# A change to a kernel

A Trainium2 kernel in raw Bass. Each change is traced through the code before it is run; then its result is given, and at the end why.

## The inputs

From the reference program:

~~~python
kernel_name = 'mk_xattn_ffn_d1_seqx_r8_5c5219'
~~~

The reference program's inputs, by name, type and shape:

~~~text
x: float32 [1, 1024, 128]
ctx_1024: float32 [1, 6404, 128]
mask_BxS2_bf1: bool [1, 6404]
L0_xattn_Wq: float32 [128, 1024]
L0_xattn_Wk: float32 [128, 256]
L0_xattn_Wv: float32 [128, 256]
L0_xattn_Wo: float32 [1024, 128]
L0_xattn_rel_pos_bias: float32 [16, 384]
L0_ffn_weight: float32 [128, 128]
L0_ffn_aux_weight1: float32 [128, 128]
L0_ffn_aux_weight2: float32 [128, 128]
L0_ffn_bias: float32 [128]
~~~

## The kernel

This version passes the check below. Parts that the changes do not touch are left out, as marked.

~~~python
from contextlib import ExitStack
import concourse.bass as bass
from concourse import mybir
ALU = mybir.AluOpType
ACT = mybir.ActivationFunctionType
AX = mybir.AxisListType
F32 = mybir.dt.float32
F32R = mybir.dt.float32r
BF16 = mybir.dt.bfloat16
F16 = mybir.dt.float16
I32 = mybir.dt.int32
U8 = mybir.dt.uint8
P = 128
ROWS = 1024
KEYS = 6404
DM = 128
HEADS = 16
GROUPS = 4
REP = HEADS // GROUPS
D = 64
CLIP = 383
ALL_TILES = -(-KEYS // 256) * 2
KEYS_PAD = ALL_TILES * P
PAD_TILES = ALL_TILES - KEYS // P
TILES = -(-KEYS // P)
KEY_ITEMS = ALL_TILES // 2
QUERY_ITEMS = ROWS // P * 2
RING = 4
SPARE_PARTS = 6
assert TILES * P % SPARE_PARTS == 0 and 2 * SPARE_PARTS <= QUERY_ITEMS
FIRST_TILES = 12
TABLE_TILES = (slice(0, FIRST_TILES), slice(FIRST_TILES, ALL_TILES))
VALUES_AT = {}
for _v in range(KEY_ITEMS):
    VALUES_AT.setdefault(1 + _v * (QUERY_ITEMS - 1) // KEY_ITEMS, []).append(_v)
UNIT = 512
HALVES = ROWS // UNIT
BLOCKS = UNIT // P
VCOLS = 2 * D + 1
ONES = 2 * D
MASKED = -1.0e9
PEN = float(2 ** 30)
ROW_NEGMAX_HI, ROW_PEN, ROW_NEGMAX_LO = 64, 65, 96
EPS = 1e-5
PIECE = 512
PIECES = -(-KEYS // PIECE)
SEEKS = BLOCKS * PIECES
LOAD = 2 * PIECE
LOADS = -(-KEYS // LOAD)
LOAD_TILES = LOAD // P
FIRST_PIECE = 3
A_BUFS = 3
S_BUFS = 3
P_BUFS = 6
STEPS = HALVES * TILES
assert STEPS % S_BUFS == 0 and STEPS % P_BUFS == 0
LAG = 5
def piece_width(c):
    return min(PIECE, KEYS - c * PIECE)
def any_near(low, keys, rows):
    return low + keys - 1 + rows - 1 > ROWS - 1 - CLIP and low < ROWS - 1 + CLIP
def near_pair(half, r, c):
    return any_near(c * PIECE + half * UNIT + r * P, piece_width(c), 2 * P)
BAND = [[t for t in range(TILES) if any_near(t * P + u * UNIT, P, UNIT)] for u in range(HALVES)]
BAND_PER_HEAD = sum(map(len, BAND))
PIECE_ORDER = [(FIRST_PIECE + c) % PIECES for c in range(PIECES)]
LOAD_ORDER = list(dict.fromkeys(c // 2 for c in PIECE_ORDER))
ORDER = [(pair * 2 + b, c) for pair in range(BLOCKS // 2) for c in PIECE_ORDER for b in range(2)]
NEAR = [[i for i, (r, c) in enumerate(ORDER) if i % 2 and near_pair(u, r - 1, c)] for u in range(HALVES)]
NEAR_PER_HEAD = sum(map(len, NEAR))
JOINS = BLOCKS // 2 * (PIECES - 1)
TABLE = max([t * P + u * UNIT + UNIT for u in range(HALVES) for t in BAND[u]]
            + [ORDER[i][1] * PIECE + ORDER[i][0] * P + u * UNIT + PIECE for u in range(HALVES) for i in NEAR[u]])
SHIFT = 15
QUIET = range(11, 20)
QUIET_PACE = 1.0
SEEK_AT = {}
_pace = [QUIET_PACE if j in QUIET else 1.0 for j in range(TILES)]
for _i in range(SEEKS):
    _step = next(j for j in range(TILES) if sum(_pace[:j + 1]) > _i * sum(_pace) / SEEKS)
    SEEK_AT.setdefault(_step, []).append(_i)
FOLDS = 3
AFTER_STEPS = FOLDS + 4
ROW_STEP = TILES + 7
TURN = TILES - SHIFT
assert STEPS % 2 == 0 and TURN % 2 == 0
ROW_PLACE = min(SEEK_AT[ROW_STEP - TILES])
ROUND_STEPS = (5, 7)
assert all(min(i for i in near) > max(SEEK_AT[ROUND_STEPS[-1] + 1]) for near in NEAR)
POOL_STEPS = [0, 2, 4, 6, 8, 50, 52, 54, 56]
LOW = []
for _s in range(0, STEPS, 2):
    LOW += [(_s, 1), (_s + 1, 1)] if _s in POOL_STEPS else [(_s, 2)]
LOW_DVE = [f for f, n in LOW if f not in POOL_STEPS]
FAR_STEP = SHIFT
def attention(nc, ins, out):
    outer = ExitStack()
    with outer:
        scr = {"k": nc.dram_tensor("k_scr", [2, GROUPS * D, KEYS_PAD], F32, kind="Internal").ap(),
               "q": nc.dram_tensor("q_scr", [2, HEADS * D, ROWS], F32, kind="Internal").ap(),
               "v": nc.dram_tensor("v_scr", [GROUPS, P, ALL_TILES * VCOLS], F16, kind="Internal").ap()}
        v_scale = outer.enter_context(nc.sbuf_tensor("v_scale", [P, 1], F32))
        keys = Keys(nc, outer)
        project(nc, ins, scr, v_scale, keys)
        attn = outer.enter_context(nc.sbuf_tensor("attn", [P, ROWS // P, HEADS * D], F32))
        den = outer.enter_context(nc.sbuf_tensor("den", [P, ROWS // P, HEADS], F32))
        attend(nc, ins, scr, v_scale, keys, attn, den)
        finish(nc, ins, attn, den, out)
class Keys:
    def __init__(self, nc, ctx):
        kcols = TILES * P
        self.hilo = ctx.enter_context(nc.sbuf_tensor("k_hilo", [P, kcols], F32R))
        self.high = ctx.enter_context(nc.sbuf_tensor("k_high", [P, kcols], F32R))
        self.seek = ctx.enter_context(nc.sbuf_tensor("k_seek", [P, kcols], F32R))
        self.s_seek = [ctx.enter_context(nc.semaphore(f"a_ks{c}")) for c in range(LOADS)]
        self.s_scores = [ctx.enter_context(nc.semaphore(f"a_k{c}")) for c in range(LOADS)]
    def cols(self, c):
        return slice(c * LOAD, min((c + 1) * LOAD, TILES * P))
    def load_seek(self, sp, scr, g, c):
        sp.dma_start(self.seek[0:D, self.cols(c)].bitcast(F32), scr["k"][0, bass.ds(g * D, D), self.cols(c)]
                     ).then_inc(self.s_seek[c], 16)
    def load_scores(self, sp, scr, g, c):
        for part, to in enumerate((self.hilo[0:D, self.cols(c)], self.hilo[D:P, self.cols(c)])):
            sp.dma_start(to.bitcast(F32), scr["k"][part, bass.ds(g * D, D), self.cols(c)]
                         ).then_inc(self.s_scores[c], 16)
        sp.dma_start(self.high[0:D, self.cols(c)].bitcast(F32), scr["k"][0, bass.ds(g * D, D), self.cols(c)]
                     ).then_inc(self.s_scores[c], 16)
def layer_norm(dve, act, x, xc, sq, st, s_dve, s_act, base_dve, base_act, factor, role):
    mean, var, sd, rs = (st[:, i, :] for i in range(4))
    wide = x.shape
    if role == "act":
        act.wait_ge(s_dve, base_dve + 6)
        act.activation(sd, var, ACT.Sqrt).then_inc(s_act, 1)
        return
    dve.tensor_reduce(mean, x, AX.X, ALU.add).then_inc(s_dve, 1)
    dve.wait_ge(s_dve, base_dve + 1)
    dve.tensor_scalar(mean, mean, -1.0 / DM, None, ALU.mult).then_inc(s_dve, 1)
    dve.wait_ge(s_dve, base_dve + 2)
    dve.tensor_tensor(xc, x, mean.unsqueeze(2).to_broadcast(wide), ALU.add).then_inc(s_dve, 1)
    dve.wait_ge(s_dve, base_dve + 3)
    dve.tensor_tensor(sq, xc, xc, ALU.mult).then_inc(s_dve, 1)
    dve.wait_ge(s_dve, base_dve + 4)
    dve.tensor_reduce(var, sq, AX.X, ALU.add).then_inc(s_dve, 1)
    dve.wait_ge(s_dve, base_dve + 5)
    dve.tensor_scalar(var, var, 1.0 / DM, EPS, ALU.mult, ALU.add).then_inc(s_dve, 1)
    dve.wait_ge(s_act, base_act + 1)
    dve.reciprocal(rs, sd).then_inc(s_dve, 1)
    dve.wait_ge(s_dve, base_dve + 7)
    dve.tensor_scalar(rs, rs, factor, None, ALU.mult).then_inc(s_dve, 1)
    dve.wait_ge(s_dve, base_dve + 8)
    dve.tensor_tensor(xc, xc, rs.unsqueeze(2).to_broadcast(wide), ALU.mult).then_inc(s_dve, 1)
def project(nc, ins, scr, v_scale, keys):
    with ExitStack() as ctx:
        def sb(name, shape, dt):
            return ctx.enter_context(nc.sbuf_tensor(name, shape, dt))
        def sem(name):
            return ctx.enter_context(nc.semaphore(name))
        x = sb("x", [P, ROWS // P, DM], F32)
        xc = sb("xc", [P, ROWS // P, DM], F32)
        sq = sb("sq", [P, ROWS // P, DM], F32)
        st = sb("st", [P, 4, ROWS // P], F32)
        xT = sb("xT", [DM, ROWS], F32)
        ident = sb("ident", [P, P], F32)
        wk = sb("wk", [DM, GROUPS * D], F32)
        wv = sb("wv", [DM, GROUPS * D], F32)
        wq = sb("wq", [DM, HEADS * D], F32)
        cos_q = sb("cos_q", [P, ROWS // P, D], F32)
        sin_q = sb("sin_q", [P, ROWS // P, D], F32)
        cos_k = sb("cos_k", [P, ALL_TILES, D], F32)
        sin_k = sb("sin_k", [P, ALL_TILES, D], F32)
        mask_in = sb("mask_in", [P, ALL_TILES], U8)
        maskf = sb("maskf", [P, ALL_TILES], F32)
        valid = sb("valid", [P, PAD_TILES], F32)
        ctxT = sb("ctxT", [DM, RING, 2 * P], F32)
        fresh = sb("fresh", [DM, RING], F32)
        largest = sb("largest", [DM, RING], F32)
        bound = sb("bound", [P, 8], F32)
        ones = sb("ones", [P, P], F32)
        t_cos = sb("t_cos", [P, 2, 512], F32)
        t_sin = sb("t_sin", [P, 2, 512], F32)
        rot = sb("rot", [P, 2, 512], F32)
        parts = sb("parts", [P, RING, 2, 512], F32R)
        vst = sb("vst", [P, RING, GROUPS, 2, VCOLS], F16)
        prod = ctx.enter_context(nc.psum_tensor("prod", [P, 2, 512], F32))
        turned = ctx.enter_context(nc.psum_tensor("turned", [P, 2, 512], F32))
        mask_row = sb("mask_row", [P, TILES * P], U8)
        row_const = sb("p_row_const", [P, 3], F32)
        v_ps = ctx.enter_context(nc.psum_tensor("v_ps", [P, 2, 512], F32))
        x_ps = ctx.enter_context(nc.psum_tensor("x_ps", [P, 2, 4, P], F32))
        s_x = sem("p_x")
        s_mask = sem("p_mask")
        s_w = sem("p_w")
        s_spare = sem("p_spare")
        s_tab = [sem("p_tab0"), sem("p_tab1")]
        s_late = sem("p_late")
        s_ctx = [sem(f"p_ctx{i}") for i in range(RING)]
        s_ln = sem("p_ln")
        s_sqrt = sem("p_sqrt")
        s_xT = sem("p_xT")
        s_xTs = sem("p_xTs")
        s_maskf = sem("p_maskf")
        s_masked = sem("p_masked")
        s_big = sem("p_big")
        s_run = sem("p_run")
        s_bnd = sem("p_bnd")
        s_bmm = sem("p_bmm")
        s_proj = sem("p_proj")
        s_terms = sem("p_terms")
        s_rot = sem("p_rot")
        s_turn = sem("p_turn")
        s_hi = sem("p_hi")
        s_lo = sem("p_lo")
        s_out = [sem(f"p_out{i}") for i in range(RING)]
        s_v = sem("p_v")
        s_vh = sem("p_vh")
        s_vl = sem("p_vl")
        s_ones = sem("p_ones")
        s_vout = [sem(f"p_vout{i}") for i in range(RING)]
        k_dst = scr["k"].rearrange("part (pair p) k -> part p pair k", p=P)
        q_dst = scr["q"].rearrange("part (pair p) k -> part p pair k", p=P)
        def after(eng, sem_, value):
            if not isinstance(value, int) or value > 0:
                eng.wait_ge(sem_, value)
        def through(eng, first, count, early, ahead=0, late=None):
            def step(n, place, turn, with_early=True, with_late=True):
                if with_early:
                    early(n, place, turn)
                if late is not None and with_late:
                    back = place - ahead
                    late(n - ahead, back % RING, turn if back >= 0 else turn - 1)
            start = first + RING + ahead
            loops = (first + count - start) // RING if count > QUERY_ITEMS else 0
            for n in range(first, start):
                step(n, n % RING, n // RING, with_late=n - ahead >= first)
            if loops:
                with eng.Fori(0, loops) as j:
                    for i in range(start, start + RING):
                        step(j * RING + i, i % RING, j + i // RING)
            for n in range(start + loops * RING, first + count + ahead):
                step(n, n % RING, n // RING, with_early=n < first + count)
        def with_values(early, ahead, late, value):
            for n in range(KEY_ITEMS, KEY_ITEMS + QUERY_ITEMS + ahead):
                if n < KEY_ITEMS + QUERY_ITEMS:
                    early(n, n % RING, n // RING)
                if late is not None and n - ahead >= KEY_ITEMS:
                    late(n - ahead, (n - ahead) % RING, (n - ahead) // RING)
                for v in VALUES_AT.get(n - KEY_ITEMS, []):
                    value(KEY_ITEMS + v, (KEY_ITEMS + v) % RING, (KEY_ITEMS + v) // RING)
        block = ctx.enter_context(nc.Block())
        @block.sync
        def _(sp):
            def load_context(n, place, v=None):
                tile = n if v is None else v
                sp.dma_start(ctxT[:, place, :], ins["ctxT"][:, bass.ds(tile * 2 * P, 2 * P)]
                             ).then_inc(s_ctx[place], 16)
            def store(n, place, dst):
                sp.wait_ge(s_lo, n + 1)
                for part in range(2):
                    sp.dma_start(dst(part), parts[:, place, part, :].bitcast(F32).rearrange(
                        "p (a n) -> p a n", n=dst(part).shape[2])).then_inc(s_out[place], 16)
            def load_tables(i):
                tiles = TABLE_TILES[i]
                sp.dma_start(cos_k[:, tiles, :], ins["cos_k"][:, tiles, :]).then_inc(s_tab[i], 16)
                sp.dma_start(sin_k[:, tiles, :], ins["sin_k"][:, tiles, :]).then_inc(s_tab[i], 16)
            def load_late():
                for to, name in ((wq[:, :], "wq"), (wv[:, :], "wv"), (cos_q[:, :, :], "cos_q"),
                                 (sin_q[:, :, :], "sin_q"), (valid[:, :], "valid")):
                    sp.dma_start(to, ins[name]).then_inc(s_late, 16)
                sp.dma_start(row_const[:, :], ins["row_const"]).then_inc(s_spare, 16)
                sp.dma_start(mask_row[D:P, :], ins["mask_row"][:, 0:TILES * P].to_broadcast([D, TILES * P])
                             ).then_inc(s_spare, 16)
            def load_keys(n, place, turn):
                i = n - KEY_ITEMS - 1
                if 0 <= i < LOADS:
                    keys.load_seek(sp, scr, 0, LOAD_ORDER[i])
            def key_item(n, place, turn):
                sp.wait_ge(s_proj, n + 1)
                sp.wait_ge(s_big, n + 1)
                if isinstance(n, int) and n + RING >= KEY_ITEMS:
                    load_context(n, place=(n + RING) % RING, v=n + RING - KEY_ITEMS)
                else:
                    load_context(n + RING, place)
                if isinstance(n, int) and n == 0:
                    load_tables(1)
                if isinstance(n, int) and n == RING - 1:
                    load_late()
                store(n, place, lambda part: k_dst[part, :, :, bass.ds(n * 2 * P, 2 * P)])
            def queries(n, place, turn):
                r, half = divmod(n - KEY_ITEMS, 2)
                store(n, place, lambda part: q_dst[part, :, half * 4:(half + 1) * 4, r * P:(r + 1) * P])
            def values(n, place, turn):
                v = n - KEY_ITEMS
                if not isinstance(n, int) or v + RING < KEY_ITEMS:
                    sp.wait_ge(s_v, v + 1)
                    load_context(n, place, v + RING)
                sp.wait_ge(s_vl, v + 1)
                sp.wait_ge(s_ones, 2 if isinstance(n, int) and v == KEY_ITEMS - 1 else 1)
                sp.dma_start(scr["v"].rearrange("g p n -> p g n")[:, :, bass.ds(v * 2 * VCOLS, 2 * VCOLS)],
                             vst[:, place].rearrange("p g t n -> p g (t n)")).then_inc(s_vout[place], 16)
# ... lines 300 to 317 left out
            def project_keys(n, place, turn):
                pe.wait_ge(s_ctx[place], (turn + 1) * 16)
                after(pe, s_terms, n - 1)
                for t in range(2):
                    mm = pe.matmul(prod[:, place % 2, t * 256:(t + 1) * 256], ctxT[:, place, t * P:(t + 1) * P],
                                   wk[:, :], start=True, stop=True)
                mm.then_inc(s_proj, 1)
            def transpose_keys(n, place, turn):
                pe.wait_ge(s_rot, n + 1)
                after(pe, s_lo, n - 1)
                for pair in range(2):
                    for t in range(2):
                        mm = pe.transpose(turned[:, place % 2, (pair * 2 + t) * P:(pair * 2 + t + 1) * P],
                                          rot[:, place % 2, t * 256 + pair * P:t * 256 + (pair + 1) * P],
                                          ident[:, :])
                mm.then_inc(s_turn, 1)
            def project_queries(n, place, turn):
                r, half = divmod(n - KEY_ITEMS, 2)
                pe.wait_ge(s_terms, n - 1)
                pe.matmul(prod[:, place % 2, :], xT[:, r * P:(r + 1) * P], wq[:, half * 512:(half + 1) * 512],
                          start=True, stop=True).then_inc(s_proj, 1)
            def transpose_queries(n, place, turn):
                pe.wait_ge(s_rot, n + 1)
                pe.wait_ge(s_lo, n - 1)
                for pair in range(4):
                    cols = slice(pair * P, (pair + 1) * P)
                    mm = pe.transpose(turned[:, place % 2, cols], rot[:, place % 2, cols], ident[:, :])
                mm.then_inc(s_turn, 1)
            def project_values(n, place, turn):
                if n == KEY_ITEMS:
                    pe.wait_ge(s_bnd, 9)
                pe.wait_ge(s_ctx[place], (turn + 1) * 16)
                after(pe, s_vl, n - KEY_ITEMS - 1)
                for t in range(2):
                    mm = pe.matmul(v_ps[:, place % 2, t * 256:(t + 1) * 256], ctxT[:, place, t * P:(t + 1) * P],
                                   wv[:, :], start=True, stop=True)
                mm.then_inc(s_v, 1)
# ... lines 355 to 370 left out
                def view(t):
                    if len(shape) == 3:
                        return t.rearrange("p (h n) -> p h n", n=D)
                    return t.rearrange("p (t g n) -> p t g n", g=GROUPS, n=D)
# ... lines 375 to 383 left out
            def mask_tables(i):
                tiles = TABLE_TILES[i]
                dve.wait_ge(s_tab[i], 32)
                for tab in (cos_k, sin_k):
                    dve.tensor_tensor(tab[:, tiles, :], tab[:, tiles, :], maskf[:, tiles].unsqueeze(2).to_broadcast(
                        [P, tiles.stop - tiles.start, D]), ALU.mult).then_inc(s_masked, 1)
                dve.wait_ge(s_masked, 2 * i + 2)
            def take_largest(count, turn):
                dve.wait_ge(s_big, count)
                dve.wait_ge(s_run, turn + 1)
                dve.tensor_tensor(largest[:, :], largest[:, :], fresh[:, :], ALU.max).then_inc(s_run, 1)
            def key_terms(n, place, turn):
                if isinstance(n, int) and 2 * n in (0, FIRST_TILES - 2):
                    mask_tables(min(n, 1))
                tiles = bass.ds(n * 2, 2)
                terms(n, place, [P, 2, GROUPS, D], cos_k[:, tiles, :].unsqueeze(2), sin_k[:, tiles, :].unsqueeze(2))
                dve.wait_ge(s_ctx[place], (turn + 1) * 16)
                if place == 0:
                    dve.wait_ge(s_run, turn + 1)
                dve.tensor_reduce(fresh[:, place:place + 1], ctxT[:, place, :], AX.X, ALU.max,
                                  apply_absolute_value=True).then_inc(s_big, 1)
                if place == RING - 1:
                    take_largest(n + 1, turn)
            def query_terms(n, place, turn):
                r, half = divmod(n - KEY_ITEMS, 2)
                terms(n, place, [P, HEADS // 2, D], cos_q[:, r:r + 1, :], sin_q[:, r:r + 1, :])
            def low(n, place, turn):
                dve.wait_ge(s_hi, n + 1)
                dve.tensor_tensor(parts[:, place, 1, :], turned[:, place % 2, :],
                                  parts[:, place, 0, :].bitcast(F32), ALU.subtract).then_inc(s_lo, 1)
            def value_low(n, place, turn):
                v = n - KEY_ITEMS
                dve.wait_ge(s_vh, v + 1)
                src = v_ps[:, place % 2, :].rearrange("p (t g n) -> p g t n", t=2, n=D)
                dve.tensor_tensor(vst[:, place, :, :, D:2 * D], src, vst[:, place, :, :, 0:D], ALU.subtract
                                  ).then_inc(s_vl, 1)
# ... lines 420 to 454 left out
            def high(n, place, turn):
                act.wait_ge(s_turn, n + 1)
                after(act, s_out[place], turn * 32)
                act.activation(parts[:, place, 0, :], turned[:, place % 2, :], ACT.Copy).then_inc(s_hi, 1)
            def value_high(n, place, turn):
                v = n - KEY_ITEMS
                act.wait_ge(s_v, v + 1)
                before = turn - KEY_ITEMS // RING - (place < KEY_ITEMS % RING)
                after(act, s_vout[place], before * 16)
                src = v_ps[:, place % 2, :].rearrange("p (t g n) -> p g t n", t=2, n=D)
                act.activation(vst[:, place, :, :, 0:D], src, ACT.Copy).then_inc(s_vh, 1)
            def spare_rows(n, place, turn):
                part = n - KEY_ITEMS
                if part < 2 * SPARE_PARTS:
                    to, cols = (keys.seek, keys.high)[part // SPARE_PARTS], TILES * P // SPARE_PARTS
                    cols = slice(part % SPARE_PARTS * cols, (part % SPARE_PARTS + 1) * cols)
                    act.activation(to[D:P, cols], mask_row[D:P, cols], ACT.Identity, scale=row_const[D:P, 0:1],
                                   bias=row_const[D:P, 1:2])
# ... lines 473 to 478 left out
            def rotate(n, place, turn):
                pool.wait_ge(s_terms, n + 1)
                after(pool, s_turn, n - 1)
                pool.tensor_tensor(rot[:, place % 2, :], t_cos[:, place % 2, :], t_sin[:, place % 2, :], ALU.add
                                   ).then_inc(s_rot, 1)
# ... lines 484 to 492 left out
def attend(nc, ins, scr, v_scale, keys, attn, den):
    with ExitStack() as ctx:
        def sb(name, shape, dt):
            return ctx.enter_context(nc.sbuf_tensor(name, shape, dt))
        def sem(name):
            return ctx.enter_context(nc.semaphore(name))
# ... lines 499 to 507 left out
        prob_lo = sb("prob_lo", [P, P_BUFS, UNIT], BF16)
# ... lines 509 to 522 left out
        s_ps = ctx.enter_context(nc.psum_tensor("s_ps", [P, S_BUFS, 512], F32))
        a_ps = ctx.enter_context(nc.psum_tensor("a_ps", [P, A_BUFS, 512], F32))
        o_ps = ctx.enter_context(nc.psum_tensor("o_ps", [P, 2, 512], F32))
# ... lines 526 to 543 left out
        s_exp = sem("a_exp")
        s_lo = sem("a_lo")
        s_plo = sem("a_plo")
# ... lines 547 to 550 left out
        def after(eng, sem_, value):
            if not isinstance(value, int) or value > 0:
                eng.wait_ge(sem_, value)
        def half_of(s):
            return s // TILES, s % TILES
        def ahead(h, s):
            return (h, s + LAG) if s + LAG < STEPS else (h + 1, s + LAG - STEPS)
        def unit(h, u):
            return h * 2 + u
        def read(eng, h, u, i):
            eng.wait_ge(s_copy, unit(h, u) * SEEKS + i + 1)
        def bank(i):
            return (i if i < ROW_PLACE else i + 1) % A_BUFS
        def pair_of(i):
            pair, place = divmod(i // 2, PIECES)
            return pair * (PIECES - 1) + place - 1
# ... lines 567 to 569 left out
            def load_seek_keys(g, loads, searched=None):
                for c in loads:
                    if searched is not None:
                        used = max(i for i, k in enumerate(PIECE_ORDER) if k // 2 == c) + 1
                        sp.wait_ge(s_seek, searched + 2 * used)
                    keys.load_seek(sp, scr, g, c)
            def load_keys(g, before):
                for c in range(LOADS):
                    lo, hi = c * LOAD_TILES, min((c + 1) * LOAD_TILES, TILES)
                    if before is not None:
                        sp.wait_ge(s_sc, before + hi)
                    keys.load_scores(sp, scr, g, c)
                    if before is not None:
                        sp.wait_ge(s_pv, before + hi)
                    sp.dma_start(values[:, lo:hi, :],
                                 scr["v"][g, :, lo * VCOLS:hi * VCOLS].rearrange("p (t n) -> p t n", n=VCOLS)
                                 ).then_inc(s_val[c], 16)
            def query(h, part, u):
                return scr["q"][part, bass.ds(h * D, D), u * UNIT:(u + 1) * UNIT]
            def load_seek(h, u):
                sp.dma_start(q_seek[0:D, u, :].bitcast(F32), query(h, 0, u)).then_inc(s_qs[u], 16)
            def load_query(h, u):
                sp.dma_start(q_hihi[0:D, u, :].bitcast(F32), query(h, 0, u)).then_inc(s_q[u], 16)
                sp.dma_start(q_hihi[D:P, u, :].bitcast(F32), query(h, 0, u)).then_inc(s_q[u], 16)
                sp.dma_start(q_low[0:D, u, :].bitcast(F32), query(h, 1, u)).then_inc(s_q[u], 16)
            def load_table(h, b):
                sp.dma_start(table[:, b, :], ins["bias_rows"](h)).then_inc(s_tab, 16)
# ... lines 597 to 629 left out
        def first_search(seek):
            for j in range(TILES):
                seek(0, 0, j)
            for j in range(SHIFT):
                seek(0, 0, TILES + j)
                seek(0, 1, j)
        def through_heads(eng, slot):
            for s in range(TURN):
                slot(0, s, True)
            with eng.Fori(0, HEADS - 1) as h:
                for s in range(TURN, STEPS):
                    slot(h, s, True)
                for s in range(TURN):
                    slot(h + 1, s, True)
            for s in range(TURN, STEPS):
                slot(HEADS - 1, s, False)
        def searched(h, s, more):
            x = s + SHIFT
            units = [(h, 0, x + TILES), (h, 1, x)]
            if more:
                units += [(h + 1, 0, x - TILES), (h + 1, 1, x - 2 * TILES)]
            return [(h2, u, j) for h2, u, j in units if 0 <= j < TILES + SHIFT]
        @block.tensor
        def _(pe):
            def seek(h, u, j, groups, followed=True):
                last = (h, 0) if u else (h - 1, 1)
                first_unit = isinstance(h, int) and h == 0 and u == 0
                for i in SEEK_AT.get(j, []):
# ... lines 658 to 672 left out
                    pe.matmul(a_ps[:, bank(i), 0:w], q_seek[:, u, r * P:(r + 1) * P],
                              k_seek[:, c * PIECE:c * PIECE + w], start=True, stop=True).then_inc(s_seek, 1)
                if j == ROW_STEP:
                    pe.wait_ge(s_after, (unit(h, u) + 1) * AFTER_STEPS)
                    if followed:
# ... lines 678 to 682 left out
            def scores(h, s):
                u, t = half_of(s)
                if t == 0:
                    pe.wait_ge(s_q[u], (h + 1) * 48)
                    pe.wait_ge(s_max, unit(h, u) + 1)
                after(pe, s_exp, h * STEPS + s - S_BUFS + 1)
                cols = slice(t * P, (t + 1) * P)
                pe.matmul(s_ps[:, s % S_BUFS, :], k_hilo[:, cols], q_hihi[:, u, :], start=True, stop=False)
                pe.matmul(s_ps[:, s % S_BUFS, :], k_high[:, cols], q_low[:, u, :], start=False, stop=True
                          ).then_inc(s_sc, 1)
            def products(h, s, groups):
                u, t = half_of(s)
                if s in POOL_STEPS:
                    pe.wait_ge(s_plo, h * len(POOL_STEPS) + POOL_STEPS.index(s) + 1)
                elif s in LOW_DVE:
                    pe.wait_ge(s_lo, h * len(LOW_DVE) + LOW_DVE.index(s) + 1)
# ... lines 699 to 710 left out
            def slots(h, first, more, groups, next_groups):
# ... lines 712 to 719 left out
                for s in both:
                    for h2, u, j in searched(h, s, more):
                        seek(h2, u, j, next_groups, more or j < ROW_STEP)
                for s in both:
                    products(h, s, groups)
            def turn(h, more, groups, next_groups, after_next):
                for s in range(TURN, STEPS, 2):
                    slots(h, s, more, groups, next_groups)
                if more:
                    for s in range(0, TURN, 2):
                        slots(h + 1, s, True, next_groups, after_next)
# ... lines 731 to 745 left out
        def _(act):
            def seek(h, u, j):
                for i in SEEK_AT.get(j, []):
# ... lines 749 to 758 left out
                    act.activation(to, a_ps[:, bank(i), 0:w], ACT.Copy).then_inc(s_copy, 1)
                if j == ROW_STEP + 1:
                    act.wait_ge(s_row, unit(h, u) + 1)
                    act.activation(q_low[D:P, u, :], a_ps[D:P, ROW_PLACE % A_BUFS, :], ACT.Copy).then_inc(s_max, 1)
# ... lines 763 to 776 left out
            def take_sums(h, u):
                act.wait_ge(s_pv, h * STEPS + (u + 1) * TILES)
                act.wait_ge(s_osum, unit(h, u) * 2 + 1)
                act.activation(o_sb[:, u, :, :].rearrange("p (a b) n -> p a (b n)", b=2),
                               o_ps[:, :, 0:2 * VCOLS], ACT.Copy).then_inc(s_o, 1)
            def slot(h, s, more):
                if s in (TILES - 1, STEPS - 1):
                    take_sums(h, s // TILES)
                if s + LAG < STEPS or more:
                    exponentials(*ahead(h, s))
                for search in searched(h, s, more):
                    seek(*search)
# ... lines 789 to 794 left out
        def _(dve):
            def near_bias_of(h, first, w):
                row = table_b[:, bass.ds(h % 2, 1), first:first + w]
                return bass.AP(row.tensor, row.offset, [row.ap[0], [P, 2], [1, w]])
            def bias_of(h, first, w):
                return table[:, bass.ds(h % 2, 1), first:first + w].rearrange("p o n -> p (o n)")
# ... lines 801 to 822 left out
                def fold(i):
                    w = PIECE >> (i + 1)
                    if i == 0:
                        dve.wait_ge(s_best, (unit(h, u) + 1) * JOINS)
                    else:
                        dve.wait_ge(s_after, n + i)
                    dve.tensor_tensor(best[:, u, :, 0:w], best[:, u, :, 0:w], best[:, u, :, w:2 * w], ALU.max
                                      ).then_inc(s_after, 1)
# ... lines 831 to 870 left out
            def near_bias(h, s):
                u, t = half_of(s)
                if t in BAND[u]:
                    dve.wait_ge(s_sc, h * STEPS + s + 1)
                    dve.scalar_tensor_tensor(
                        out=s_ps[:, s % S_BUFS, :], in0=bias_of(h, t * P + u * UNIT, UNIT),
                        scalar=keep[:, t:t + 1], in1=s_ps[:, s % S_BUFS, :], op0=ALU.mult, op1=ALU.add
                    ).then_inc(s_band, 1)
            def low_parts(h, s):
                for first, n in LOW:
                    if first + n - 1 == s and first not in POOL_STEPS:
                        bufs = slice(first % P_BUFS, first % P_BUFS + n)
                        dve.wait_ge(s_exp, h * STEPS + s + 1)
                        dve.tensor_tensor(prob_lo[:, bufs, :], prob[:, bufs, :], prob_hi[:, bufs, :, 1],
                                          ALU.subtract).then_inc(s_lo, 1)
            def slot(h, s, more):
                if s + LAG < STEPS or more:
                    near_bias(*ahead(h, s))
                if s + LAG - 1 < STEPS or more:
                    low_parts(*ahead(h, s - 1))
                for search in searched(h, s, more):
                    seek(*search)
# ... lines 893 to 909 left out
        def _(pool):
            def take_output(h, u):
                pool.wait_ge(s_o, unit(h, u) + 1)
                blocks = slice(u * BLOCKS, (u + 1) * BLOCKS)
                pool.tensor_tensor(attn[:, blocks, bass.ds(h * D, D)], o_sb[:, u, :, 0:D], o_sb[:, u, :, D:2 * D],
                                   ALU.add).then_inc(s_osum, 1)
                pool.tensor_tensor(den[:, blocks, bass.ds(h, 1)], o_sb[:, u, :, ONES:ONES + 1],
                                   v_scale[:, :].unsqueeze(1).to_broadcast([P, BLOCKS, 1]), ALU.mult
                                   ).then_inc(s_osum, 1)
            def low_part(h, s):
                if s in POOL_STEPS:
                    pool.wait_ge(s_exp, h * STEPS + s + 1)
                    pool.tensor_tensor(prob_lo[:, s % P_BUFS, :], prob[:, s % P_BUFS, :],
                                       prob_hi[:, s % P_BUFS, :, 1], ALU.subtract).then_inc(s_plo, 1)
            def slot(h, s, more):
                if s + LAG < STEPS or more:
                    low_part(*ahead(h, s))
                if s == TILES + 3:
                    take_output(h, 0)
                if s == 3 and not (isinstance(h, int) and h == 0):
                    take_output(h - 1, 1)
# ... lines 931 to 935 left out
def finish(nc, ins, attn, den, out):
    with ExitStack() as ctx:
        def sb(name, shape, dt):
            return ctx.enter_context(nc.sbuf_tensor(name, shape, dt))
        def sem(name):
            return ctx.enter_context(nc.semaphore(name))
        NB = ROWS // P
        NE = HEADS * D // P
# ... lines 944 to 955 left out
        tr = ctx.enter_context(nc.psum_tensor("tr", [P, 4, 512], F32))
        acc = ctx.enter_context(nc.psum_tensor("acc", [P, 2, 512], F32))
# ... lines 958 to 974 left out
        def tr_bank(i):
            return tr[:, i % 4, :]
        def normalise(eng, e, done):
            cols = attn[:, :, e * P:(e + 1) * P].rearrange("p r (h n) -> p r h n", h=2)
            eng.tensor_tensor(cols, cols, den[:, :, 2 * e:2 * e + 2].unsqueeze(3).to_broadcast([P, NB, 2, D]),
                              ALU.mult).then_inc(done, 1)
        @block.gpsimd
        def _(pool):
            pool.wait_ge(s_den, 1)
            for e in range(1, NE, 2):
                normalise(pool, e, s_norm2)
        @block.sync
        def _(sp):
            sp.dma_start(ident[:, :], ins["ident"]).then_inc(s_in, 16)
            sp.dma_start(wo[:, :, :], ins["wo"]).then_inc(s_in, 16)
            sp.dma_start(x[:, :, :], ins["x"]).then_inc(s_in, 16)
            sp.dma_start(w[:, :, :], ins["w"]).then_inc(s_in, 16)
            sp.dma_start(bias[:, :], ins["bias"]).then_inc(s_in, 16)
            for half in range(2):
                sp.wait_ge(s_res, half + 1)
                sp.dma_start(out[:, half * 4:(half + 1) * 4, :], res[:, half * 4:(half + 1) * 4, :]
                             ).then_inc(s_out, 16)
            sp.wait_ge(s_out, 32)
# ... lines 998 to 1076 left out
        def _(act):
            for e in range(NE):
                act.wait_ge(s_tr, 2 * e + 2)
                if e >= 2:
                    act.wait_ge(s_acc, e - 1)
                act.copy(attnT[:, e % 2, 512:1024], tr[:, (2 * e + 1) % 4, :]).then_inc(s_ev2, 1)
            layer_norm(None, act, x1[:, :, :], xc[:, :, :], sq[:, :, :], st, s_ln, s_sqrt, 0, 0, 1.0, "act")
            for half in range(2):
                act.wait_ge(s_mm, 4 + half + 1)
                act.activation(hT[:, 4, half * 512:(half + 1) * 512], acc[:, half, :], ACT.Tanh,
                               bias=bias[:, 0:1]).then_inc(s_y, 1)
def build(nc, aps):
    ins = dict(aps)
    ext = aps["bias_ext"]
    def bias_rows(h):
        row = ext[bass.ds(h, 1), 0:TABLE]
        return overlapped(row)
    def overlapped(row):
        return bass.AP(row.tensor, row.offset, [[1, P], [1, TABLE]])
    ins["bias_rows"] = bias_rows
    attention(nc, ins, aps["out"])
def kernel(x, ctx_1024, mask_BxS2_bf1, L0_xattn_Wq, L0_xattn_Wk, L0_xattn_Wv, L0_xattn_Wo,
# ... lines 1099 to 1113 left out
    def rotary(fn, positions):
        angle = (inv * positions.astype(f32)[:, None]).astype(np.float64)
        return fn(angle).astype(f32).reshape(-1, P, D).transpose(1, 0, 2)
# ... lines 1117 to 1136 left out
    aps = {k[3:]: nc.dram_tensor(k, v.shape, mybir.dt.from_np(v.dtype), kind="ExternalInput").ap()
           for k, v in arrays.items()}
    aps["out"] = nc.dram_tensor("out", (P, ROWS // P, DM), F32, kind="ExternalOutput").ap()
# ... lines 1140 to 1143 left out
~~~

## The check

Each version is built for the chip and then run in the instruction-level simulator with its race detector on. The run must end, and the outputs must be finite and agree with the reference within bounds. A version can fail by a data race, a semaphore race, a deadlock, NaN or inf, wrong values, a read of memory that it has not written, or a refusal by the build. The simulator fills memory that was never written with NaN and refuses most reads of bytes that still belong to an earlier tile.

## Change 1, to the kernel above

~~~diff
--- before.py
+++ after.py
@@ -87,7 +87,7 @@
 ROW_PLACE = min(SEEK_AT[ROW_STEP - TILES])
 ROUND_STEPS = (5, 7)
 assert all(min(i for i in near) > max(SEEK_AT[ROUND_STEPS[-1] + 1]) for near in NEAR)
-POOL_STEPS = [0, 2, 4, 6, 8, 50, 52, 54, 56]
+POOL_STEPS = [1, 3, 5, 7, 9, 51, 53, 55, 57]
 LOW = []
 for _s in range(0, STEPS, 2):
     LOW += [(_s, 1), (_s + 1, 1)] if _s in POOL_STEPS else [(_s, 2)]
~~~

### Trace

1. The single hunk changes `POOL_STEPS` from even steps [0, 2, 4, 6, 8, 50, 52, 54, 56] to odd steps [1, 3, 5, 7, 9, 51, 53, 55, 57]. It feeds `LOW`, `LOW_DVE`, DVE `low_parts`, Pool `low_part` and PE `products`. It touches `prob_lo` slots, `prob`, `prob_hi`, and semaphores `s_lo`, `s_plo`, `s_exp`.

2. Constants: TILES = ceil(6404/128) = 51, STEPS = 102, P_BUFS = 6, LAG = 5. The length of `POOL_STEPS` stays 9, so `h * len(POOL_STEPS)` is unchanged.

3. `LOW` is built over `range(0, STEPS, 2)`, so `_s` is always even. Before: `_s` = 0 gave (0,1),(1,1), and likewise for the other eight, leaving 42 pairs and 18 singles. After: no even `_s` is in `POOL_STEPS`, so `LOW` = (0,2),(2,2),…,(100,2), 51 pairs.

4. `LOW_DVE = [f for f, n in LOW if f not in POOL_STEPS]` is now 0, 2, …, 100, length 51; before it was 60 − 9 = 51. The length agrees, the indices differ.

5. Do the `s_lo` counts still match? `low_parts` fires when `first + n - 1 == s and first not in POOL_STEPS`: once at each odd s, 51 increments a head. `products` waits `h * len(LOW_DVE) + LOW_DVE.index(s) + 1`: s=0 waits 1, s=50 waits 26, s=100 waits 51, h=1, s=0 waits 52. Each value is the increment of the pair that starts at s, so the count is exact.

6. Do the `s_plo` counts match? `low_part` increments once per step in `POOL_STEPS`: s=1 gives 1, s=9 gives 5, s=51 gives 6, s=57 gives 9. `products` at s=1 waits 1, at s=57 waits 9. These agree provided `low_part` is called for every step, including those before LAG in head 0; that prologue is left out.

7. Can the new waits deadlock? `products(h,0)` waits `s_lo` ≥ 1, and that DVE op now waits `s_exp` ≥ 2, not 1. Pairs such as (10,2) had this same shape: exponential s+1 before product s. Exponentials run LAG = 5 steps ahead (`exponentials(*ahead(h, s))`), so exponential 1 does not need product 0 by the printed offsets. At (50,2) the pair spans the halves: step 51 is u=1, t=0, and its scores wait `s_max` ≥ unit+1. ACT sets it at `j == ROW_STEP + 1` = 59, which for unit (h,1) is x = s + 15, s = 44. That precedes slot 46, where exponential 51 is issued. ACT's `take_sums` at s=50 waits `s_pv` ≥ 51, needing product 50, hence exponential 51, issued four slots earlier. No cycle is found in the printed lines.

8. Who writes `prob_lo` for step 1? DVE, pair (0,2): `bufs = slice(first % P_BUFS, first % P_BUFS + n)` = 0:2, writing `prob_lo[:, 0:2, :]` after `dve.wait_ge(s_exp, h * STEPS + s + 1)` = 2. Pool, s=1: `prob_lo[:, s % P_BUFS, :]` = slot 1, after `pool.wait_ge(s_exp, h * STEPS + s + 1)` = 2. Both engines write slot 1, released by the same value of `s_exp`.

9. Is either write ordered after the other? `low_parts` has no wait on `s_plo`, and `low_part` has no wait on `s_lo`; both functions are printed whole. The Trainium skill, "Trainium Architecture — The Big Picture", says engines run in parallel and synchronise only through semaphores, and that unsynced access to the same memory is a hazard. An indirect order would need exponential 1's successors to chain one write to the other, but each write depends only on `s_exp` ≥ 2 and its own engine's earlier work. This is an unordered write-write on SBUF. Before the change the singles (0,1),(1,1) gave Pool slot 0 and DVE slot 1, disjoint.

10. The overlap repeats: s=3 slot 3 against pair 2:4, s=5 slot 5 against 4:6, s=7 slot 1 against 0:2, s=51 slot 3 against (50,2) at 2:4, s=57 slot 3 against (56,2) at 2:4. That is nine per head, on every head.

11. Values: both engines compute `prob - prob_hi[..., 1]` for the same slot, so the data would match up to rounding, and every slot is written before PE reads it. PE's read at s=1 waits `s_plo` only, but product 0 already waited for the DVE pair, which orders that read. Tensor shapes are unchanged, with no space growth.

12. Partly left out: `products`, `slots`, `exponentials` and the prologues; nothing is assumed about them.

13. Ranking: the DVE and Pool double write of `prob_lo` slot 1 at head 0, step 1 exists on every schedule and comes at the start of the first head's steps. No deadlock, semaphore miscount or build refusal follows from the printed lines. The forecast is that the race detector reports a data race there.

Verdict before the run: it fails with a data race (chance of passing: 4 in 100).

### Result

The version failed with a data race.

~~~text
RaceCondition: Single-core race (core 0)
WRITE(prob_lo) without proper synchronization with prior op WRITE(prob_lo) which is DVE instruction #309, but this WRITE is only synchronized with DVE instructions through #308.
Prior Instruction I-11405 : DVE TensorTensor wait:S[a_exp]>=2 out=[dt.bfloat16@prob_lo_set:[[3072, 128], [1, 1024]]] in=[dt.float32@prob_set:[[3072, 128], [1, 1024]], dt.bfloat16@prob_set+1:[[6144, 128], [2, 1024]]] op=AluOpType.subtract  update:S[a_lo]++1
Current Instruction I-12544 :  PL TensorTensor wait:S[a_exp]>=2 out=[dt.bfloat16@prob_lo_set+512:[[3072, 128], [1, 512]]] in=[dt.float32@prob_set+512:[[3072, 128], [1, 512]], dt.bfloat16@prob_set+1025:[[6144, 128], [2, 512]]] op=AluOpType.subtract  update:S[a_plo]++1
~~~

## Trying a fix

Steps 8 and 9 found this fault. I-11405 is the DVE pair (0, 2), 1024 columns; I-12544 is Pool step 1, 512 columns at offset 512, both after a_exp>=2. LOW must test _s + 1 in POOL_STEPS, which separates all nine overlaps.

~~~diff
--- before.py
+++ after.py
@@ -91,5 +91,5 @@
 LOW = []
 for _s in range(0, STEPS, 2):
-    LOW += [(_s, 1), (_s + 1, 1)] if _s in POOL_STEPS else [(_s, 2)]
+    LOW += [(_s, 1), (_s + 1, 1)] if _s + 1 in POOL_STEPS else [(_s, 2)]
 LOW_DVE = [f for f, n in LOW if f not in POOL_STEPS]
 FAR_STEP = SHIFT
~~~

DVE now writes slot 0 for step 0 and Pool slot 1 for step 1, and likewise at the other eight places. LOW_DVE keeps its 51 even starts, so the s_lo counts hold; s_plo keeps nine. Each product waits for its own low part. The buffers keep their size. The remaining risk is a left-out prologue or buffer-reuse wait that relies on even Pool steps, which seems unlikely. Chance of passing: 90 in 100.

The patched version passed the check.

The pass confirms that splitting the nine pairs removes the double write, and that the left-out prologues accept odd Pool steps; it was not run on a chip. For the check the patch cures the fault and gives up none of the change. "Each product waits for its own low part" is false: product 11 waits on neither list and rests on product 10's `s_lo` wait. With the patched test, an even entry in `POOL_STEPS` would go unsplit in `LOW`: DVE would skip the whole pair, and the odd step after it would have no writer.

## Why change 1 failed

The check requires an order between two writes to the same bytes by two engines, even where both write the same value, as the message shows. Before the change every entry of `POOL_STEPS` was even, so the stride-2 loop met each one and split its pair, and `first not in POOL_STEPS` kept DVE off the Pool's slot.

A chip is likely unharmed (not run). Both engines compute the same subtraction for slot 1, and PE passes `s_lo` at product 0 and `s_plo` at product 1 before using it, though the matmuls that read it are left out.

On a chip. Only the checker objects to this; by the code and the pages no harm to the result on a chip follows (not run).

The trace in hindsight. Steps 8 and 9 decided it.

Step 7 has one false clause: "that DVE op now waits `s_exp` ≥ 2, not 1". The first DVE op of the passing kernel, the single (1,1), also waited 2. The wait of 1 belonged to Pool's step 0, which product 0 reached through `s_plo`. The other counts hold on recount.

Step 6 rested on the left-out prologue; the message shows that Pool's step 1 is issued, and the patched version passes with the odd list. Steps 7 and 11 rested on left-out lines of `exponentials`, `slots` and `products`. Step 12 is therefore wrong to say that nothing is assumed about those parts. The race stopped the failing version, so its deadlock and value claims stay not run.

To carry over. When a list that divides steps between two engines is edited, rebuild every table derived from it by hand, and check that each buffer slot still has exactly one writer per step, or an order between its writers. A loop with stride 2 from 0 that tests only `_s` itself never sees odd entries, while a direct membership test on every step does.
